# A change to a kernel

A Trainium2 kernel in raw Bass. Each change is traced through the code before it is run; then its result is given, and at the end why.

## The inputs

From the reference program:

~~~python
kernel_name = 'mk_sandwich_d1_jaxref_r8_84cd4a'
~~~

The reference program's inputs, by name, type and shape:

~~~text
L0_attn_x: float32 [8, 512, 128]
L0_attn_norm_g: float32 [128]
L0_attn_norm_b: float32 [128]
L0_attn_Wq: float32 [128, 1024]
L0_attn_Wkv: float32 [128, 2048]
L0_attn_q_scale: float32 [64]
L0_attn_k_scale: float32 [64]
L0_attn_null_kv: float32 [16, 4, 64]
L0_attn_Wout: float32 [1024, 128]
L0_ffn_weight: float32 [128, 128]
L0_ffn_bias: float32 [128]
~~~

## The kernel

This version passes the check below. Parts that the changes do not touch are left out, as marked.

~~~python
from contextlib import ExitStack
import concourse.bass as bass
from concourse import mybir
F32 = mybir.dt.float32
F32R = mybir.dt.float32r
ALU = mybir.AluOpType
ACT = mybir.ActivationFunctionType
AX = mybir.AxisListType
B, N, DIM = 8, 512, 128
H, DH, NNULL = 16, 64, 2
PAIRS = H // 2
TT = N // 128
KT = (N + NNULL + 127) // 128
KCOLS = KT * 128
# ... lines 15 to 18 left out
KEYS = N + NNULL
BOUND = 64.0
DIST = 384 + N + NNULL
EPS = 1e-5
Q0 = [max(0, 128 * kt - NNULL) for kt in range(KT)]
QN = [N - q for q in Q0]
PCOL = [sum(QN[:kt]) for kt in range(KT)]
PW = sum(QN)
CHUNKS = [(0,), (1,), (2, 3, 4)]
NC = len(CHUNKS)
CW = [sum(QN[kt] for kt in c) for c in CHUNKS]
# ... lines 30 to 36 stand in the diff
    if first:
        uses = [("wd", 0) if k[0] == "xd" else k for k in uses if k[0] not in ("y", "f")]
# ... lines 39 to 62 stand in the diff
    def __init__(self, b, first=False, last=False):
        self.b, self.first, self.last = b, first, last
        self.uses = bank_uses(first, last)
        if first:
            self.start, self.before = [len(u) for u in USES_PRO], USES_PRO
        else:
            self.start = [(b - 1) * len(loop) + (len(pro) + len(one)) for pro, one, loop in
                          zip(USES_PRO, bank_uses(True, False), bank_uses(False, False))]
            self.before = bank_uses(False, False)
        self.shift = PAIRS
    def _at(self, bank, key):
        if key in self.uses[bank]:
            return self.start[bank] + self.uses[bank].index(key)
        before = self.before[bank]
        return self.start[bank] - (len(before) - before.index((key[0], key[1] + self.shift)))
# ... lines 78 to 87 stand in the diff
        return slot(table, u, self.first, self.last)
    def ahead(self, v):
        return v < PAIRS or not self.last
    def behind(self, v):
        return v >= 0 or not self.first
    def pair(self, v):
        return self.b * PAIRS + v
class Prologue(Body):
# ... lines 96 to 101 stand in the diff
        self.b, self.first, self.last = B - 1, False, True
        self.uses, self.before, self.shift = USES_TAIL, last.uses, 0
        self.start = [s + len(u) for s, u in zip(last.start, last.uses)]
def every_batch(eng, prologue, body, tail):
    prologue(Prologue())
    body(Body(0, first=True))
    with eng.Fori(1, B - 1) as b:
        body(Body(b))
    body(Body(B - 1, last=True))
    tail(Tail())
def wait_apart(eng, sem, value, carrier):
    eng.wait_ge(sem, value)
    if not isinstance(value, int):
        eng.sem_inc(carrier, 1)
DVE_STEPS_PRO, DVE_STEPS_FIRST, DVE_STEPS_LOOP = 20, 30, 58
def layer(nc, ins, out):
# ... lines 118 to 120 left out
    with ExitStack() as ctx:
        def sb(name, shape, dt=F32):
            return ctx.enter_context(nc.sbuf_tensor(name, shape, dt))
# ... lines 124 to 133 left out
        w_q, w_k, w_v = (split(n, [128, H * DH]) for n in ("w_q", "w_k", "w_v"))
# ... lines 135 to 142 left out
        x_in = sb("x_in", [128, TT, DIM])
        x1 = sb("x1", [128, TT, DIM])
        stats, mv = sb("stats", [128, TT, 6]), sb("mv", [128, TT, 2])
        var, lnv, rstd = sb("var", [128, TT]), sb("lnv", [128, TT]), sb("rstd", [128, TT])
        fstats, fmv = sb("fstats", [128, TT, 6]), sb("fmv", [128, TT, 2])
        fvar, flnv, frstd = sb("fvar", [128, TT]), sb("flnv", [128, TT]), sb("frstd", [128, TT])
        xln, xn = sb("xln", [128, TT, DIM]), sb("xn", [128, TT, DIM])
        xlnT = split("xlnT", [128, KCOLS])
        xnT = split("xnT", [128, N])
        k_hi, k_lo = split("k", [128, PAIRS, KEYS])
        q_hi, q_lo = [[sb(f"q_{part}{s}", [128, N], F32R) for s in range(2)] for part in ("hi", "lo")]
        k_rows = sb("k_rows", [128, PAIRS * KEYS], F32R)
        q_rows = [sb(f"q_rows{s}", [128, N], F32R) for s in range(2)]
# ... lines 156 to 163 stand in the diff
        w_in = heads[:, 0:6, :].rearrange("p (w a) n -> p w (a n)", w=3)
        y_sb, u_sb, tmp = (sb(n, [128, TT, DIM]) for n in ("y_sb", "u_sb", "tmp"))
        amax, scl, rscl = sb("amax", [128, TT * 4]), sb("scl", [128, TT * 4]), sb("rscl", [128, TT * 4])
        g_x, g_s, g_h, g_y = (sb(n, [128, N]) for n in ("g_x", "g_s", "g_h", "g_y"))
        scale_rows, large = sb("scale_rows", [1, 2 * DH]), sb("large", [1, 1])
        is_large = sb("is_large", [1, 1], mybir.dt.int32)
        def flat(t):
# ... lines 171 to 174 left out
        ps_work = psum("ps_work", [128, 3, 512])
        consts_in, late_in = sem("consts_in"), sem("late_in")
        weights_in = [sem(f"weights_in{i}") for i in range(3)]
# ... lines 178 to 180 left out
        w_high, w_low = sem("w_high"), sem("w_low")
        work_filled = [sem(f"work_filled{i}") for i in range(3)]
        work_evacuated = [sem(f"work_evacuated{i}") for i in range(3)]
        x_high = [sem(f"x_high{k}") for k in range(2)]
        xn_split = sem("xn_split")
        squared, reduced, ss_ln, rooted = sem("squared"), sem("reduced"), sem("ss_ln"), sem("rooted")
# ... lines 187 to 201 left out
        qk_scaled = sem("qk_scaled")
# ... lines 203 to 230 left out
        HALF = [slice(0, DH), slice(DH, 128)]
        BIAS = [slice(0, PAD + 1), slice(DH, DH + PAD + 1)]
        block = ctx.enter_context(nc.Block())
        @block.sync
        def _(sp):
            x_t = x.rearrange("b (t p) d -> b p t d", p=128)
            out_t = out.rearrange("b (t p) d -> b p t d", p=128)
            def one(t, b):
                return t[bass.ds(b, 1)].rearrange("b p t d -> p (b t) d")
# ... lines 240 to 247 stand in the diff
            sp.dma_start(b_sb[:], norm_b.rearrange("(p a) -> p a", a=1)).then_inc(consts_in, 16)
            for rows in HALF:
                sp.dma_start(qs_sb[rows, :], q_scale.rearrange("(p a) -> p a", a=1)).then_inc(consts_in, 16)
                sp.dma_start(ks_sb[rows, :], k_scale.rearrange("(p a) -> p a", a=1)).then_inc(consts_in, 16)
            sp.dma_start(w_in[:, 2, :], wkv[:, 1024:2048]).then_inc(weights_in[2], 16)
            sp.dma_start(key_bias[:], c_bias).then_inc(late_in, 16)
            sp.dma_start(wf_sb[:], weight).then_inc(late_in, 16)
            sp.dma_start(bias_sb[:], bias.partition_broadcast(128)).then_inc(late_in, 16)
            null4 = null_kv.rearrange("(u a) (n c) d -> c n u a d", a=2, c=2)
            sp.wait_ge(cleared, 1)
            sp.dma_start(null_v[0:NNULL, :], null4[1].rearrange("n u a d -> n (u a) d")).then_inc(late_in, 16)
            sp.dma_start(wout_sb[:], wout.rearrange("(u p) n -> p u n", p=128)).then_inc(wout_in, 16)
            def search():
                nulls = null_kv.rearrange("h c (d a) -> h c d a", a=1)
                sp.dma_start(s_dist, c_dist).then_inc(s_dist_in, 16)
                def one_pair(b, u, i):
                    sp.dma_start(s_x[:], one(x_t, b)).then_inc(s_loaded, 16)
                    sp.dma_start(s_wq, wq[:, bass.ds(u * 128, 128)]).then_inc(s_loaded, 16)
                    sp.dma_start(s_wk, wkv[:, bass.ds(u * 128, 128)]).then_inc(s_loaded, 16)
                    for half in range(2):
                        for n in range(NNULL):
                            src = nulls[bass.ds(u * 2 + half, 1), 2 * n].rearrange("h d a -> (h d) a")
                            sp.dma_start(s_k[HALF[half], n:n + 1], src, allow_slow_non_contiguous=True) \
                                .then_inc(s_loaded, 16)
                    sp.dma_start(s_slopes, c_slopes[bass.ds(u * 2, 2)].partition_broadcast(128)).then_inc(s_loaded, 16)
                    sp.wait_ge(s_maxima, i + 1)
                    for half in range(2):
                        sp.dma_start(maxima[bass.ds(i, 1), half].rearrange("a (t p) -> p (a t)", p=128),
                                     s_neg[:, TT * half:TT * half + TT], allow_slow_non_contiguous=True).then_inc(s_stored, 16)
                each_pair(sp, one_pair)
                sp.wait_ge(s_stored, S_ROUNDS * 32)
            if_large(sp, search)
            def store(b):
                sp.dma_start(one(out_t, b), out_sb[:].rearrange("p (t d) -> p t d", d=DIM)).then_inc(out_stored, 16)
            def load_x1(b):
                sp.dma_start(x1[:], one(x_t, b)).then_inc(x1_loaded, 16)
            def prologue(c):
                load_x1(0)
            def body(c):
                if not c.last:
                    sp.wait_ge(normed, c.b * 2 + 1)
                    sp.dma_start(x_in[:], one(x_t, c.b + 1)).then_inc(x_loaded, 16)
                if not c.first:
                    sp.wait_ge(out_ready, c.b)
                    store(c.b - 1)
                    load_x1(c.b)
            def tail(c):
                sp.wait_ge(out_ready, B)
# ... lines 296 to 299 left out
        def _(pool):
# ... lines 301 to 314 left out
            def mask(c, u, j):
                for half in range(2):
# ... lines 317 to 321 left out
                    for kt in CHUNKS[j]:
                        if kt > 0:
                            width = min(128, QN[kt])
                            tk = p[:, PCOL[kt]:PCOL[kt] + width]
                            last = pool.affine_select(out=tk, in_=tk, compare_op=ALU.is_ge, fill=0.0,
# ... lines 327 to 338 left out
            def add_rest(c, u):
                for half in range(2):
                    p, a = probs[u % 2][half], added[u % 2][half]
                    pool.wait_ge(masked, c.pair(u) * 2 + half + 1)
                    for kt in range(2, KT):
                        at = Q0[kt] - Q0[1]
# ... lines 345 to 351 left out
            def set_rows(c, v):
                if not isinstance(c, Prologue):
                    wait_apart(pool, scored, (c.pair(v) - 1) * 2 * NC, pool_waited)
                with pool.If(large_flag > 0):
                    for half in range(2):
                        row = DH * half + MAX_ROW
                        pool.dma_start(q_rows[v % 2][row:row + 1, :], maxima[bass.ds(c.pair(v), 1), half]).then_inc(max_in, 16)
                    wait_apart(pool, max_in, c.pair(v) * 32 + 32, pool_waited)
# ... lines 360 to 377 left out
        def _(act):
            act.preload_act_table_set("natural_log_exp_and_others")
            def search():
                def one_pair(b, u, i):
                    for k in range(2):
# ... lines 383 to 385 left out
                        act.activation(rstd[:], lnv[:], ACT.Exp, scale=-0.5).then_inc(s_rstd, 1)
                    act.wait_ge(s_summed, i + 1)
                    act.activation(s_qr, ps_work[:, 2, :], ACT.Ln)
                    act.activation(s_kr[:, NNULL:NNULL + N], ps_heads[:], ACT.Ln)
                    act.activation(s_kr[:, 0:NNULL], ps_work[:, 0, 0:NNULL], ACT.Ln).then_inc(s_ln, 1)
                    act.wait_ge(s_ln, i * 3 + 3)
                    act.activation(s_qr, s_qr, ACT.Exp, scale=-0.5)
                    act.activation(s_kr, s_kr, ACT.Exp, scale=-0.5).then_inc(s_roots, 1)
                each_pair(act, one_pair)
            if_large(act, search)
            def exps(c, u, j):
                p0, v = PCOL[CHUNKS[j][0]], u % PAIRS
                for half in range(2):
                    k = (u * NC + j) * 2 + half
                    act.wait_ge(scored, c.b * (PAIRS * 2 * NC) + k + 1)
                    if j == 0 and half == 0 and c.behind(u - 2):
# ... lines 402 to 416 stand in the diff
                act.activation(r_s[:], ps_work[:, TURN, :], ACT.Ln).then_inc(work_evacuated[TURN], 1)
                act.wait_ge(work_evacuated[TURN], n + 1)
                act.activation(r_s[:], r_s[:], ACT.Exp, scale=-1.0).then_inc(root_ready, 1)
            def high_q(c, v):
                act.wait_ge(work_filled[TURN], c.n("qT", v) + 1)
                if not isinstance(c, Prologue):
                    act.wait_ge(scored, (c.pair(v) - 1) * 2 * NC)
                act.activation(q_hi[v % 2][:], ps_work[:, TURN, :], ACT.Copy, scale=qk_scale[:, 0:1]).then_inc(q_high, 1)
            def high_k(c, v):
                act.wait_ge(work_filled[TURN], c.n("kT", v) + 1)
                act.activation(k_hi[:, v % PAIRS, NNULL:NNULL + N], ps_work[:, TURN, :], ACT.Copy).then_inc(k_high, 1)
            def rstd_of(ready, k, v, ln, ln_done, dst, done):
# ... lines 429 to 431 left out
                act.activation(dst[:], ln[:], ACT.Exp, scale=-0.5).then_inc(done, 1)
            def high_x(c, k):
                n, bank = c.w("xT", k)
                act.wait_ge(work_filled[bank], n + 1)
                if k == 0:
                    act.activation(xlnT[0][:, NNULL:NNULL + N], ps_work[:, bank, :], ACT.Copy).then_inc(x_high[0], 1)
                else:
                    act.activation(xnT_f, ps_work[:, bank, :], ACT.Identity, bias=b_sb[:, 0:1], scale=g_sb[:, 0:1]) \
                        .then_inc(work_evacuated[bank], 1)
                    act.wait_ge(work_evacuated[bank], n + 1)
                    act.activation(xnT[0][:], xnT_f, ACT.Copy).then_inc(x_high[1], 1)
            def evacuate_work(c, uses):
                for what, t in uses:
                    if what == "xT":
                        high_x(c, t)
                    if what in ("v0", "v1") and t > 0:
                        n, bank = c.w(what, t)
                        cols = slice(0, 512) if what == "v0" else slice(512, 1024)
                        act.wait_ge(work_filled[bank], n + 1)
                        act.activation(v_sb[:, t, cols], ps_work[:, bank, :], ACT.Copy).then_inc(work_evacuated[bank], 1)
            def split_weights(k, parts):
                act.wait_ge(weights_in[k], 16)
                act.activation(parts[0][:], w_in[:, k, :], ACT.Copy).then_inc(w_high, 1)
# ... lines 455 to 462 stand in the diff
                act.activation(null_r[:], null_r[:], ACT.Exp, scale=-0.5).then_inc(null_r_ready, 1)
                act.wait_ge(cleared, 2)
# ... lines 465 to 477 stand in the diff
                for u in STEPS:
                    if c.behind(u - 1):
# ... lines 480 to 502 stand in the diff
                for k in range(3):
                    rstd_of(fvar_ready, (B - 1) * 3 + k, fvar, flnv, fvar_ln, frstd, frstd_ready)
            every_batch(act, prologue, body, tail)
        @block.tensor
        def _(pe):
            def search():
                def one_pair(b, u, i):
                    pe.wait_ge(s_turn, i + 1)
                    for k, src in enumerate((xln, xn)):
                        for t in range(TT):
                            mm = pe.transpose(ps_work[:, k, 128 * t:128 * t + 128], src[:, t, :], ident[:])
                    mm.then_inc(s_turned, 1)
                    pe.wait_ge(s_features, i + 1)
                    pe.matmul(ps_work[:, 0, :], s_wq, s_xnT, start=True, stop=True)
                    pe.matmul(ps_work[:, 1, :], s_wk, s_xT, start=True, stop=True).then_inc(s_projected, 1)
# ... lines 518 to 520 left out
                    pe.matmul(ps_work[:, 0, 0:NNULL], ones2[:], s_kr[:, 0:NNULL], start=True, stop=True).then_inc(s_summed, 1)
                    pe.wait_ge(s_operands, i + 1)
                    for half in range(2):
                        for t in range(TT):
                            n = half * TT + t
                            if n > 1:
                                pe.wait_ge(s_read, i * 2 * TT + n - 1)
                            q = s_q[HALF[half], 128 * t:128 * t + 128]
                            at = 2 * (n % 2)
# ... lines 530 to 535 left out
            def use_work(c, *key):
                n, bank = c.w(*key)
                if not (isinstance(n, int) and n < 1):
                    pe.wait_ge(work_evacuated[bank], n)
                return ps_work[:, bank, :]
            def filled(c, *key):
                return work_filled[c.w(*key)[1]]
            def product(out_, a, b_):
# ... lines 544 to 573 stand in the diff
                    at_keys = u * KEYS + 128 * kt
                    end = min(128 * kt + 128, KEYS)
                    tiles = [k_hi[:, u, 128 * kt:end], k_lo[:, u, 128 * kt:end],
                             k_hi[:, u, 128 * kt:end], k_rows[:, at_keys:at_keys + end - 128 * kt]]
                    parts = list(zip(tiles, (q_hi, q_hi, q_lo, q_rows), (HALF, HALF, HALF, BIAS)))
                    for n, (kk, qq, rows) in enumerate(parts):
                        for half in range(2):
                            o = ps_scores[0:end - 128 * kt, (k + half) % 4, at:at + QN[kt]]
                            mm = pe.matmul(o, kk[rows[half], :], qq[u % 2][rows[half], Q0[kt]:],
                                           start=(n == 0), stop=(n == len(parts) - 1))
                            if kt == CHUNKS[j][-1] and n == len(parts) - 1:
                                mm.then_inc(scored, 1)
                    at += QN[kt]
            def weigh(c, u):
# ... lines 588 to 591 left out
                for kt in range(KT):
                    for half in range(2):
                        h0 = DH * (2 * (u % PAIRS) + half)
                        mm = pe.matmul(ps_heads[HALF[half], Q0[kt]:], v_sb[:, kt, h0:h0 + DH],
                                       probs[u % 2][half][:, PCOL[kt]:PCOL[kt] + QN[kt]],
                                       start=(kt == 0), stop=(kt == KT - 1))
                mm.then_inc(weighted, 1)
            def sums(c, u):
                o = use_work(c, "sum", u)
                pe.wait_ge(summed, c.pair(u) * 2 + 2)
                for half in range(2):
                    pe.matmul(o[HALF[half], 0:Q0[1]], ones[:], probs[u % 2][half][:, 0:Q0[1]], start=True, stop=True)
                for half in range(2):
                    mm = pe.matmul(o[HALF[half], Q0[1]:], ones[:], added[u % 2][half][:], start=True, stop=True)
                mm.then_inc(work_filled[TURN], 1)
            def value_tile(c, half, t):
                o = use_work(c, f"v{half}", t)
                product(o, [p[:, 128 * t:128 * t + 128] for p in xlnT],
                        [w[:, 512 * half:512 * half + 512] for w in w_v]).then_inc(filled(c, f"v{half}", t), 1)
            def transposes(o, src, done):
                for t in range(TT):
                    mm = pe.transpose(o[:, 128 * t:128 * t + 128], src(t), ident[:])
                mm.then_inc(done, 1)
            def turn_x(c, b, k):
                src = (xln, xn)[k]
# ... lines 617 to 620 left out
            def add_out(o, t, pairs):
                for v in pairs:
                    mm = pe.matmul(o, heads[:, v, 128 * t:128 * t + 128], wout_sb[:, v, :],
                                   start=(v == 0), stop=(v == PAIRS - 1))
                return mm
            def project_out(c, k):
                pe.wait_ge(headed, c.pair(0))
                o = use_work(c, "y", k)
                for i in range(2):
                    mm = add_out(o[:, 128 * i:128 * i + 128], 2 * k + i, range(PAIRS))
                mm.then_inc(filled(c, "y", k), 1)
# ... lines 632 to 634 left out
            def linear(c):
                o = use_work(c, "f", 0)
                pe.wait_ge(work_evacuated[0], c.w("xd", 0)[0] + 1)
                for t in range(TT):
                    mm = pe.matmul(o[:, 128 * t:128 * t + 128], xdT[:, 128 * t:128 * t + 128], wdT[:],
                                   start=True, stop=True)
                mm.then_inc(filled(c, "f", 0), 1)
            def prologue(c):
                pe.wait_ge(consts_in, 16 * N_CONST)
                o = use_work(c, "null", 0)
                pe.wait_ge(null_ready, 1)
                pe.matmul(o[:, 0:PAIRS * NNULL], ones2[:], null_sq[:].rearrange("p u n -> p (u n)"),
# ... lines 647 to 659 stand in the diff
                pe.wait_ge(late_in, 16 * N_LATE)
            def fill(c, uses):
                for what, t in uses:
                    if what == "v0":
                        value_tile(c, 0, t)
                    if what == "v1":
                        value_tile(c, 1, t)
                    if what == "y":
                        project_out(c, t)
                    if what == "xd":
                        turn_xd(c, c.b - 1)
                    if what == "wd":
                        pe.wait_ge(wd_ready, 1)
                        pe.transpose(use_work(c, "wd", 0)[:, 0:128], wd_sb, ident[:]).then_inc(work_filled[0], 1)
                    if what == "f":
                        linear(c)
                    if what == "xT":
                        turn_x(c, c.b + 1, t)
            def body(c):
# ... lines 679 to 699 stand in the diff
                pe.wait_ge(headed, c.pair(PAIRS - 2))
                for t in range(TT):
                    add_out(ps_scores[:, t, 0:DIM], t, range(PAIRS - 2))
                weigh(c, PAIRS - 1)
                sums(c, PAIRS - 1)
                pe.wait_ge(headed, c.pair(PAIRS - 1))
                for t in range(TT):
                    add_out(ps_scores[:, t, 0:DIM], t, [PAIRS - 2])
                pe.wait_ge(headed, c.pair(PAIRS))
                for t in range(TT):
                    mm = add_out(ps_scores[:, t, 0:DIM], t, [PAIRS - 1])
                mm.then_inc(y_summed, 1)
# ... lines 712 to 715 left out
        def _(dve):
            own = Steps(dve, step, dve_waited)
            stepped, settle = own.stepped, own.settle
            def fetch(c, *key):
                n, bank = c.w(*key)
                dve.wait_ge(work_filled[bank], n + 1)
                return ps_work[:, bank, :]
            dve.wait_ge(scales_in, 32)
            dve.tensor_tensor(scale_rows[:, 0:DH], scale_rows[:, 0:DH], scale_rows[:, DH:2 * DH], ALU.mult).then_inc(found, 1)
            dve.wait_ge(found, 1)
            dve.tensor_reduce(large[:], scale_rows[:, 0:DH], AX.X, ALU.max, apply_absolute_value=True).then_inc(found, 1)
            dve.wait_ge(found, 2)
            dve.tensor_scalar(is_large[:], large[:], BOUND / SCALE, None, ALU.is_gt).then_inc(large_found, 1)
            def search():
# ... lines 730 to 733 left out
                def one_pair(b, u, i):
# ... lines 735 to 764 left out
                    for half in range(2):
                        for t in range(TT):
                            n = half * TT + t
                            dve.wait_ge(s_scored, i * 2 * TT + n + 1)
                            at = 2 * (n % 2)
# ... lines 770 to 779 left out
                dve.tensor_tensor(qk_scale[:], qs_sb[:], ks_sb[:], ALU.mult).then_inc(found, 1)
                dve.wait_ge(found, 3)
                dve.tensor_scalar(qk_scale[:], qk_scale[:], SCALE, None, ALU.mult).then_inc(found, 1)
# ... lines 783 to 795 left out
            def standardise(dst, src, agg, r):
                for t in range(TT):
                    last = dve.tensor_scalar(dst[:, t, :], src[:, t, :], agg[:, t, 0:1], r[:, t:t + 1],
# ... lines 799 to 811 left out
            def evacuate_x(c, k):
                mid = slice(NNULL, NNULL + N)
                if k == 0:
                    src = fetch(c, "xT", 0)
                    dve.wait_ge(x_high[0], c.b + 2)
                    dve.tensor_tensor(xlnT[1][:, mid], src, xlnT[0][:, mid], ALU.subtract).then_inc(evacuated(c, "xT", k), 1)
                else:
                    dve.wait_ge(x_high[1], c.b + 2)
                    dve.tensor_tensor(xnT[1][:], xnT_f, xnT[0][:], ALU.subtract).then_inc(xn_split, 1)
            def evacuate_v(c, half, t):
                cols = slice(512 * half, 512 * half + 512)
                src = fetch(c, f"v{half}", t)
                if t == 0:
                    ins_ = dve.tensor_tensor(v_sb[:, 0, cols], src, null_v[:, cols], ALU.add)
# ... lines 826 to 844 stand in the diff
                src = fetch(c, "kT", v)
                dve.wait_ge(k_high, c.pair(v) + 1)
                dve.tensor_tensor(k_lo[:, u, mid], src, k_hi[:, u, mid], ALU.subtract).then_inc(work_evacuated[TURN], 1)
            def split_q(c, v):
                s = v % 2
                src = fetch(c, "qT", v)
                dve.wait_ge(q_high, c.pair(v) + 1)
                dve.scalar_tensor_tensor(q_lo[s][:], src, qk_scale[:, 0:1], q_hi[s][:],
                                         ALU.mult, ALU.subtract).then_inc(work_evacuated[TURN], 1)
            def finish_heads(c, u):
                dve.wait_ge(root_ready, c.pair(u) + 1)
                dve.wait_ge(weighted, c.pair(u) + 1)
                dve.tensor_tensor(heads[:, u % PAIRS, :], ps_heads[:, :], r_s[:], ALU.mult).then_inc(headed, 1)
# ... lines 858 to 898 left out
            def finish_y(c, k):
                src = fetch(c, "y", k)
                dve.tensor_copy(flat(y_sb)[:, 256 * k:256 * k + 256], src[:, 0:256]).then_inc(evacuated(c, "y", k), 1)
                if k == 1:
                    for i in range(2):
                        n, bank = c.w("y", i)
# ... lines 905 to 921 left out
            def finish_f(c):
                n, bank = c.w("f", 0)
                dve.tensor_tensor(y_sb[:], fetch(c, "f", 0).rearrange("p (t d) -> p t d", d=DIM),
                                  bias_sb[:].rearrange("p (a d) -> p a d", a=1).to_broadcast([128, TT, DIM]),
                                  ALU.add).then_inc(work_evacuated[bank], 1)
                dve.wait_ge(work_evacuated[bank], n + 1)
# ... lines 928 to 933 left out
            def evacuate(c, uses, shared=False):
                for what, t in uses:
# ... lines 936 to 939 left out
                    if what == "xd":
                        dve.tensor_copy(xdT, fetch(c, "xd", 0)).then_inc(evacuated(c, "xd", 0), 1)
                    if what == "wd":
                        dve.tensor_copy(wdT[:], fetch(c, "wd", 0)[:, 0:128]).then_inc(evacuated(c, "wd", 0), 1)
                    if what == "f":
                        finish_f(c)
                    if what == "xT":
                        evacuate_x(c, t)
            def low_weights(k, parts):
                dve.wait_ge(w_high, k + 1)
                dve.tensor_tensor(parts[1][:], w_in[:, k, :], parts[0][:], ALU.subtract).then_inc(w_low, 1)
            def prologue(c):
                own.start(0)
                prep_stats(0)
                prep_xln(0)
# ... lines 955 to 968 stand in the diff
                dve.wait_ge(null_r_ready, 1)
                stepped(dve.scalar_tensor_tensor(null_sq[:], null_r[:], 1e12, null_k[:], ALU.min, ALU.mult))
                settle()
# ... lines 972 to 989 stand in the diff
                for u in STEPS:
                    if c.behind(u - 2):
# ... lines 992 to 1003 stand in the diff
                        if u == 2:
                            prep_xln(c.b + 1)
                    if c.first:
                        if u == 4:
                            quantise_scale(wf_sb[:], 128)
                        if u == 5:
                            quantise_round(128)
                    if not c.first:
# ... lines 1012 to 1117 left out
~~~

## The check

Each version is built for the chip and then run in the instruction-level simulator with its race detector on. The run must end, and the outputs must be finite and agree with the reference within bounds. A version can fail by a data race, a semaphore race, a deadlock, NaN or inf, wrong values, a read of memory that it has not written, or a refusal by the build. The simulator fills memory that was never written with NaN and refuses most reads of bytes that still belong to an earlier tile.

## Change 1, to the kernel above

~~~diff
--- before.py
+++ after.py
@@ -30,7 +30,7 @@
 STEPS = range(PAIRS)
 MIDDLE = {0: [("v0", 2)], 1: [("y", 0)], 2: [("v1", 0)], 3: [("v1", 2)], 4: [("v1", 4)], 5: [("xT", 1)], 6: [("xd", 0)],
           7: [("v0", 0)]}
-LATE = {0: [("v0", 3)], 1: [("y", 1)], 2: [("v1", 1)], 3: [("v1", 3)], 5: [("xT", 0)], 6: [("f", 0)], 7: [("v0", 1)]}
+LATE = {0: [("v0", 3)], 1: [("y", 1)], 2: [("v1", 1)], 3: [("v1", 3)], 4: [("xT", 0)], 6: [("f", 0)], 7: [("v0", 1)]}
 END = {0: [("v0", 4)]}
 def slot(table, u, first, last):
     uses = table.get(u, [])
@@ -39,24 +39,27 @@
     if last:
         uses = [k for k in uses if k[0] != "xT" and not (k[0] == "v0" and u == 7)]
     return uses
+def group_of(u):
+    return ("q", u + 2) if u % 2 == 0 else ("k", u + 3)
+def step_of(what, v):
+    return v - v % 2 - (2 if what == "q" else 3)
 def bank_uses(first, last):
     a, b, c = [], [], []
     for u in STEPS:
         if u + 1 < PAIRS or not last:
             c += [("qT", u + 1)]
+        if group_of(u)[1] < PAIRS or not last:
+            a += [("tok", u)]
         if u + 2 < PAIRS or not last:
-            a += [("q", u + 2)]
-            b += [("k", u + 2)]
-        if u + 1 < PAIRS or not last:
-            c += [("kT", u + 1)]
+            c += [("kT", u + 2)]
         a += slot(MIDDLE, u, first, last)
         b += slot(LATE, u, first, last) + slot(END, u, first, last)
         if u > 0 or not first:
             c += [("sum", u - 1)]
     return [a, b, c]
-USES_PRO = [[("xT", 1), ("q", PAIRS), ("q", PAIRS + 1)],
-            [("null", 0), ("xT", 0), ("k", PAIRS), ("k", PAIRS + 1)],
-            [("v0", 0), ("qT", PAIRS), ("kT", PAIRS), ("v0", 1)]]
+USES_PRO = [[("xT", 1), ("tok", 5), ("tok", 6), ("tok", 7)],
+            [("null", 0), ("xT", 0)],
+            [("kT", PAIRS), ("kT", PAIRS + 1), ("qT", PAIRS), ("v0", 0), ("v0", 1)]]
 USES_TAIL = [[("xd", 0)], [("f", 0)], [("sum", PAIRS - 1)]]
 TURN = 2
 class Body:
@@ -78,10 +81,11 @@
     def w(self, *key):
         bank = next(i for i, uses in enumerate(self.uses) if key in uses)
         return self._at(bank, key), bank
-    def q(self, v):
-        return self._at(0, ("q", v))
-    def k(self, v):
-        return self._at(1, ("k", v))
+    def tok(self, u):
+        return self._at(0, ("tok", u))
+    def late(self, u):
+        uses = [slot(LATE, s, self.first, self.last) + slot(END, s, self.first, self.last) for s in range(u)]
+        return self.start[1] + sum(len(x) for x in uses)
     def n(self, *key):
         return self._at(TURN, key)
     def place(self, table, u):
@@ -96,6 +100,8 @@
     def __init__(self):
         self.b, self.first, self.last = -1, False, False
         self.uses, self.start = USES_PRO, [0] * 3
+    def late(self, u):
+        return len(USES_PRO[1])
 class Tail(Body):
     def __init__(self):
         last = Body(B - 1, last=True)
@@ -156,8 +162,8 @@
         v_sb = sb("v_sb", [128, KT, H * DH])
         r_s = sb("r_s", [128, N])
         sq = sb("sq", [128, 2, N])
-        ss, ln_ss, r_qk = sb("ss", [128, 4 * TT]), sb("ln_ss", [128, 4 * TT]), sb("r_qk", [128, 4 * TT])
-        qn, kn = [[sb(f"{name}{s}", [128, N]) for s in range(2)] for name in ("qn", "kn")]
+        ss, ln_ss, r_tok = sb("ss", [128, 4 * TT]), sb("ln_ss", [128, 4 * TT]), sb("r_tok", [128, 4 * TT])
+        qn, kn = [sb(name, [128, TT, 256]) for name in ("qn", "kn")]
         probs = [[sb(f"probs{s}{h}", [128, PW]) for h in range(2)] for s in range(2)]
         added = [[sb(f"added{s}{h}", [128, QN[1]]) for h in range(2)] for s in range(2)]
         heads = sb("heads", [128, PAIRS, N])
@@ -240,8 +246,8 @@
             for i, t in enumerate((q_scale, k_scale)):
                 sp.dma_start(scale_rows[:, DH * i:DH * i + DH], t.rearrange("(a n) -> a n", a=1)).then_inc(scales_in, 16)
             sp.dma_start(x_in[:], one(x_t, 0)).then_inc(x_loaded, 16)
-            sp.dma_start(w_in[:, 0, :], wq).then_inc(weights_in[0], 16)
-            sp.dma_start(w_in[:, 1, :], wkv[:, 0:1024]).then_inc(weights_in[1], 16)
+            sp.dma_start(w_in[:, 0, :], wkv[:, 0:1024]).then_inc(weights_in[0], 16)
+            sp.dma_start(w_in[:, 1, :], wq).then_inc(weights_in[1], 16)
             sp.dma_start(ident[:], c_ident).then_inc(consts_in, 16)
             sp.dma_start(ones2[:], c_ones2).then_inc(consts_in, 16)
             sp.dma_start(g_sb[:], norm_g.rearrange("(p a) -> p a", a=1)).then_inc(consts_in, 16)
@@ -402,15 +408,14 @@
                         act.wait_ge(work_filled[TURN], c.n("sum", u - 2) + 1)
                     act.activation(probs[v % 2][half][:, p0:p0 + CW[j]], ps_scores[:, k % 4, 0:CW[j]], ACT.Exp,
                                    bias=key_bias[:, 2 * v + half:2 * v + half + 1]).then_inc(exped, 1)
-            def squares(c, v):
-                act.wait_ge(work_filled[0], c.q(v) + 1)
-                act.wait_ge(work_filled[1], c.k(v) + 1)
+            def squares(c, u):
+                act.wait_ge(work_filled[0], c.tok(u) + 1)
                 act.activation(sq[:], ps_work[:, 0:2, :], ACT.Square).then_inc(squared, 1)
-            def roots(c, v):
-                act.wait_ge(reduced, c.pair(v) + 1)
+            def roots(c, u):
+                act.wait_ge(reduced, c.pair(u) + 4)
                 act.activation(ln_ss[:], ss[:], ACT.Ln).then_inc(ss_ln, 1)
-                act.wait_ge(ss_ln, c.pair(v) + 1)
-                act.activation(r_qk[:], ln_ss[:], ACT.Exp, scale=-0.5).then_inc(rooted, 1)
+                act.wait_ge(ss_ln, c.pair(u) + 4)
+                act.activation(r_tok[:], ln_ss[:], ACT.Exp, scale=-0.5).then_inc(rooted, 1)
             def root_sum(c, v):
                 n = c.n("sum", v)
                 act.wait_ge(work_filled[TURN], n + 1)
@@ -455,8 +460,8 @@
             def prologue(c):
                 rstd_of(var_ready, 0, var, lnv, var_ln, rstd, rstd_ready)
                 rstd_of(var_ready, 1, var, lnv, var_ln, rstd, rstd_ready)
-                split_weights(0, w_q)
-                split_weights(1, w_k)
+                split_weights(0, w_k)
+                split_weights(1, w_q)
                 act.wait_ge(work_evacuated[1], c.w("null", 0)[0] + 1)
                 act.activation(null_r[:], null_sq[:], ACT.Ln).then_inc(null_ln, 1)
                 act.wait_ge(null_ln, 1)
@@ -465,13 +470,17 @@
                 act.wait_ge(consts_in, 16 * N_CONST)
                 high_x(c, 0)
                 high_x(c, 1)
+                squares(c, 5)
+                roots(c, 5)
+                high_k(c, PAIRS)
+                squares(c, 6)
+                roots(c, 6)
+                high_k(c, PAIRS + 1)
                 split_weights(2, w_v)
-                for v in (PAIRS, PAIRS + 1):
-                    squares(c, v)
-                    roots(c, v)
+                squares(c, 7)
+                roots(c, 7)
                 act.wait_ge(qk_scaled, 1)
                 high_q(c, PAIRS)
-                high_k(c, PAIRS)
                 act.wait_ge(late_in, 16 * N_LATE)
                 evacuate_work(c, [("v0", 1)])
             def body(c):
@@ -480,23 +489,23 @@
                         exps(c, u - 1, 2)
                     if c.ahead(u + 1):
                         high_q(c, u + 1)
+                    if c.ahead(group_of(u)[1]):
+                        squares(c, u)
+                    exps(c, u, 0)
+                    if c.ahead(group_of(u)[1]):
+                        roots(c, u)
                     if c.ahead(u + 2):
-                        squares(c, u + 2)
-                    exps(c, u, 0)
-                    if c.ahead(u + 2):
-                        roots(c, u + 2)
-                    if c.ahead(u + 1):
-                        high_k(c, u + 1)
+                        high_k(c, u + 2)
                     exps(c, u, 1)
+                    if c.behind(u - 1):
+                        root_sum(c, u - 1)
                     evacuate_work(c, c.place(MIDDLE, u))
                     if u in (1, 2) and not c.last:
                         rstd_of(var_ready, (c.b + 1) * 2 + u - 1, var, lnv, var_ln, rstd, rstd_ready)
                     if u in (2, 3, 7) and not c.first:
                         rstd_of(fvar_ready, (c.b - 1) * 3 + (2, 3, 7).index(u), fvar, flnv, fvar_ln, frstd, frstd_ready)
-                    if u == 5 and not c.last:
+                    if u == 4 and not c.last:
                         evacuate_work(c, c.place(LATE, u))
-                    if c.behind(u - 1):
-                        root_sum(c, u - 1)
             def tail(c):
                 exps(c, PAIRS - 1, 2)
                 root_sum(c, PAIRS - 1)
@@ -544,30 +553,29 @@
                 pe.matmul(out_, a[0], b_[0], start=True, stop=False)
                 pe.matmul(out_, a[0], b_[1], start=False, stop=False)
                 return pe.matmul(out_, a[1], b_[0], start=False, stop=True)
-            def project(c, v):
-                cols = slice(128 * (v % PAIRS), 128 * (v % PAIRS) + 128)
-                for what, weights, src, lead in (("q", w_q, xnT, 0), ("k", w_k, xlnT, NNULL)):
-                    o = use_work(c, what, v)
-                    if isinstance(c, Prologue):
-                        pe.wait_ge(w_low, 1 if what == "q" else 2)
-                    for t in range(TT):
-                        at = lead + 128 * t
-                        mm = product(o[:, 128 * t:128 * t + 128], [x_[:, at:at + 128] for x_ in src],
-                                     [w[:, cols] for w in weights])
-                    mm.then_inc(filled(c, what, v), 1)
+            def project(c, u):
+                what, v = group_of(u)
+                weights, src, lead = (w_q, xnT, 0) if what == "q" else (w_k, xlnT, NNULL)
+                cols = slice(128 * (v % PAIRS), 128 * (v % PAIRS) + 256)
+                if isinstance(c, Prologue) and u < 7:
+                    pe.wait_ge(w_low, 1 if what == "k" else 2)
+                use_work(c, "tok", u)
+                pe.wait_ge(work_evacuated[1], c.late(u))
+                for t in range(TT):
+                    at = lead + 128 * t
+                    o = ps_work[:, t // 2, 256 * (t % 2):256 * (t % 2) + 256]
+                    mm = product(o, [x_[:, at:at + 128] for x_ in src], [w[:, cols] for w in weights])
+                mm.then_inc(work_filled[0], 1)
             def turn(c, what, v):
-                src = (qn if what == "qT" else kn)[v % 2]
-                if what == "qT":
-                    pe.wait_ge(work_evacuated[0], c.q(v) + 1)
-                else:
-                    pe.wait_ge(work_evacuated[1], c.k(v) + 1)
-                transposes(use_work(c, what, v), lambda t: src[:, 128 * t:128 * t + 128], work_filled[TURN])
+                src, col = (qn if what == "qT" else kn), 128 * (v % 2)
+                pe.wait_ge(work_evacuated[0], c.tok(step_of(what[0], v)) + 1)
+                transposes(use_work(c, what, v), lambda t: src[:, t, col:col + 128], work_filled[TURN])
             def scores(c, u, j):
                 k = (u * NC + j) * 2
                 if not (c.first and k < 4):
                     pe.wait_ge(exped, c.b * (PAIRS * 2 * NC) + k - 2)
                 if j == 0:
-                    pe.wait_ge(work_evacuated[TURN], c.n("kT", u) + 1)
+                    pe.wait_ge(work_evacuated[TURN], c.n("qT", u) + 1)
                     pe.wait_ge(rows_set, c.pair(u) + 1)
                 at = 0
                 for kt in CHUNKS[j]:
@@ -647,13 +655,15 @@
                           start=True, stop=True).then_inc(work_filled[1], 1)
                 turn_x(c, 0, 0)
                 turn_x(c, 0, 1)
+                project(c, 5)
+                turn(c, "kT", PAIRS)
                 x_turned(c)
-                project(c, PAIRS)
+                project(c, 6)
+                turn(c, "kT", PAIRS + 1)
+                project(c, 7)
+                turn(c, "qT", PAIRS)
                 pe.wait_ge(w_low, 3)
                 value_tile(c, 0, 0)
-                project(c, PAIRS + 1)
-                turn(c, "qT", PAIRS)
-                turn(c, "kT", PAIRS)
                 value_tile(c, 0, 1)
                 pe.wait_ge(rows_in, 16 * N_ROWS)
                 pe.wait_ge(wout_in, 16)
@@ -679,21 +689,22 @@
                 for u in STEPS:
                     if c.ahead(u + 1):
                         turn(c, "qT", u + 1)
-                    if c.ahead(u + 2):
-                        if u + 2 == PAIRS:
+                    if c.ahead(group_of(u)[1]):
+                        if u == 6:
                             x_turned(c)
-                        project(c, u + 2)
+                        project(c, u)
                     scores(c, u, 0)
                     scores(c, u, 1)
-                    if c.ahead(u + 1):
-                        turn(c, "kT", u + 1)
+                    if c.ahead(u + 2):
+                        turn(c, "kT", u + 2)
                     if c.behind(u - 1):
                         weigh(c, u - 1)
+                        sums(c, u - 1)
                     fill(c, c.place(MIDDLE, u))
+                    if c.ahead(group_of(u)[1]):
+                        pe.wait_ge(work_evacuated[0], c.tok(u) + 1)
                     fill(c, c.place(LATE, u))
                     fill(c, c.place(END, u))
-                    if c.behind(u - 1):
-                        sums(c, u - 1)
                     scores(c, u, 2)
             def tail(c):
                 pe.wait_ge(exped, B * PAIRS * 2 * NC)
@@ -826,19 +837,20 @@
                 else:
                     ins_ = dve.tensor_copy(v_sb[:, t, cols], src)
                 ins_.then_inc(evacuated(c, f"v{half}", t), 1)
-            def reduce_squares(c, v):
-                dve.wait_ge(squared, c.pair(v) + 1)
+            def reduce_squares(c, u):
+                dve.wait_ge(squared, c.pair(u) + 4)
                 dve.tensor_reduce(ss[:], sq[:].rearrange("p w (g d) -> p (w g) d", d=DH), AX.X, ALU.add).then_inc(reduced, 1)
-            def normalise(c, what, v):
-                bank, dst, r = (0, qn, r_qk[:, 0:2 * TT]) if what == "q" else (1, kn, r_qk[:, 2 * TT:4 * TT])
-                src = fetch(c, what, v)
-                dve.wait_ge(rooted, c.pair(v) + 1)
-                if not isinstance(c, Prologue):
-                    dve.wait_ge(work_filled[TURN], c.n(what + "T", v - 2) + 1)
-                dve.scalar_tensor_tensor(dst[v % 2][:].rearrange("p (g d) -> p g d", d=DH),
-                                         r.rearrange("p (g d) -> p g d", d=1).to_broadcast([128, 2 * TT, DH]), 1e12,
-                                         src.rearrange("p (g d) -> p g d", d=DH), ALU.min, ALU.mult) \
-                    .then_inc(work_evacuated[bank], 1)
+            def normalise(c, u):
+                what, v = group_of(u)
+                fetch(c, "tok", u)
+                dve.wait_ge(rooted, c.pair(u) + 4)
+                if u == 7 or not isinstance(c, Prologue):
+                    dve.wait_ge(work_filled[TURN], c.n(what + "T", v - 1) + 1)
+                dst = qn if what == "q" else kn
+                dve.scalar_tensor_tensor(dst[:].rearrange("p t (g d) -> p (t g) d", d=DH),
+                                         r_tok[:].rearrange("p (g d) -> p g d", d=1).to_broadcast([128, 4 * TT, DH]), 1e12,
+                                         ps_work[:, 0:2, :].rearrange("p w (g d) -> p (w g) d", d=DH), ALU.min, ALU.mult) \
+                    .then_inc(work_evacuated[0], 1)
             def split_k(c, v):
                 u = v % PAIRS
                 mid = slice(NNULL, NNULL + N)
@@ -955,14 +967,14 @@
                 prep_xn(0)
                 dve.wait_ge(null_in, 64)
                 dve.tensor_tensor(null_sq[:], null_k[:], null_k[:], ALU.mult).then_inc(null_ready, 1)
-                low_weights(0, w_q)
+                low_weights(0, w_k)
                 src = fetch(c, "null", 0)[:, 0:PAIRS * NNULL]
                 dve.tensor_copy(null_sq[:].rearrange("p u n -> p (u n)"), src).then_inc(work_evacuated[1], 1)
                 dve.wait_ge(cleared, 2)
                 dve.wait_ge(consts_in, 16 * N_CONST)
                 evacuate_x(c, 0)
                 evacuate_x(c, 1)
-                low_weights(1, w_k)
+                low_weights(1, w_q)
                 stepped(dve.tensor_tensor(qk_scale[:], qs_sb[:], ks_sb[:], ALU.mult))
                 settle()
                 dve.tensor_scalar(qk_scale[:], qk_scale[:], SCALE, None, ALU.mult).then_inc(qk_scaled, 1)
@@ -972,18 +984,19 @@
                 stepped(dve.tensor_copy(k_hi[:, :, 0:NNULL], null_sq[:]))
                 settle()
                 stepped(dve.tensor_tensor(k_lo[:, :, 0:NNULL], null_sq[:], k_hi[:, :, 0:NNULL], ALU.subtract))
+                reduce_squares(c, 5)
+                normalise(c, 5)
+                split_k(c, PAIRS)
+                reduce_squares(c, 6)
+                normalise(c, 6)
+                split_k(c, PAIRS + 1)
                 low_weights(2, w_v)
-                reduce_squares(c, PAIRS)
-                normalise(c, "q", PAIRS)
-                normalise(c, "k", PAIRS)
+                reduce_squares(c, 7)
+                normalise(c, 7)
+                dve.wait_ge(qk_scaled, 1)
+                split_q(c, PAIRS)
                 dve.wait_ge(late_in, 16 * N_LATE)
                 evacuate_v(c, 0, 0)
-                reduce_squares(c, PAIRS + 1)
-                normalise(c, "q", PAIRS + 1)
-                normalise(c, "k", PAIRS + 1)
-                dve.wait_ge(qk_scaled, 1)
-                split_q(c, PAIRS)
-                split_k(c, PAIRS)
                 own.check(DVE_STEPS_PRO)
             def body(c):
                 own.start(DVE_STEPS_PRO if c.first else (c.b - 1) * DVE_STEPS_LOOP + (DVE_STEPS_PRO + DVE_STEPS_FIRST))
@@ -992,12 +1005,11 @@
                         finish_heads(c, u - 2)
                     if c.ahead(u + 1):
                         split_q(c, u + 1)
+                    if c.ahead(group_of(u)[1]):
+                        reduce_squares(c, u)
+                        normalise(c, u)
                     if c.ahead(u + 2):
-                        reduce_squares(c, u + 2)
-                        normalise(c, "q", u + 2)
-                        normalise(c, "k", u + 2)
-                    if c.ahead(u + 1):
-                        split_k(c, u + 1)
+                        split_k(c, u + 2)
                     if not c.last:
                         if u == 1:
                             prep_stats(c.b + 1)
~~~

### Trace

1. The diff, in order.
- LATE moves ("xT",0) from step 5 to step 4.
- group_of/step_of are added. bank_uses puts one ("tok",u) in bank 0, removes bank 1's k uses, and moves kT to u+2. USES_PRO is rewritten.
- Body.tok and Body.late replace q and k. Prologue.late returns 2.
- r_tok replaces r_qk. qn and kn become single [128,4,256] buffers.
- w_in slots 0 and 1 swap between wq and wk. split_weights and low_weights follow.
- squares uses tok counts, and roots pair counts with offset +4. Their order on ACT changes, and root_sum moves ahead of MIDDLE.
- project fills banks 0 and 1 for two pairs of q or of k. turn reads a column half. scores waits on qT.
- The PE prologue and body are reordered: sums comes right after weigh, and a tok wait stands before LATE.
- DVE: reduce_squares/normalise are done once per step, and split_k(u+2).

2. Shapes. Token tile t goes to bank t//2, columns 256*(t%2), so four tiles of 256 fill two banks exactly, each matmul inside one bank. `"p w (g d) -> p (w g) d"` gives 16 groups of 64, qn viewed as `(t g)` gives 16, and r_tok has 4*TT=16. The orders agree (t*4+g). There is one PSUM input. SBUF for qn and kn stays 16 KiB per partition in all.

3. Groups. u=0: q 2,3. u=1: k 4,5. u=2: q 4,5. u=5: k 8,9. u=6: q 8,9. u=7: k 10,11. The first v is always even, so `128 * (v % 2)` selects the right half, and v%8 is at most 6, so 256 columns fit. step_of inverts this: kT3 gives -1, kT4 gives 1, qT1 gives -2.

4. Prologue counts. Bank 0 is xT1=0, tok5=1, tok6=2, tok7=3. Project(5) waits evacuated[0]>=1 (ACT's xT1) and evacuated[1]>=2 (null, xT0). The second covers xlnT's low half, and its high half through x_high. w_low>=1 is now w_k. Project(6) follows x_turned and w_low>=2. TURN is kT8, kT9, qT8, v0 0, v0 1, the PE order.

5. Do the prologue engines block one another? ACT squares(5), roots(5), high_k(8) meet DVE reduce, normalise, split_k(8) and PE turn kT8. Project(6) needs evacuated[0]>=2 from normalise(5). kT9 needs TURN evacuated>=1. normalise(7) waits kT9 filled, index 1, value 2, which PE issues before project(7). w_v's split follows high_k(9) on ACT, and its low part follows split_k(9) on DVE. Everything proceeds.

6. squared/reduced/rooted: pair(5) in the prologue is -3, so the wait is 1; u=7 gives 3; body u=0 gives 4. There are eight per non-last batch and the offsets match. sq is rewritten only after tok fill, hence after the previous normalise. r_tok is rewritten after `reduced`, which DVE issues behind the previous normalise.

7. First body: turn qT1 waits evacuated[0]>=3: start 4, less (4-2), plus 1. Project(0) waits n=4. scores(0,0) waits TURN at 5-(5-2)+1=3, which also covers kT8 and kT9. For b>=1 the lookup in the previous table counts from its end; the ends tok6, xd/wd, tok7, v0 and qT8, kT9, sum6 are alike for first and middle bodies.

8. Single-buffered kn: can normalise(1) wait forever? It waits for kT3, issued by PE at step 1 after project(1) and scores(1,0/1). kT3 needs the evacuation of qT2, and split_q(2) precedes normalise(1) on DVE. scores(1,1) needs exped>=6, from exps(0,2), the first ACT work of step 1. No cycle. For qn, normalise(0) waits for qT1, issued before project(0).

9. Bank 1 has no tok count of its own. Before project, `late(u)` counts every LATE/END use of earlier steps: late(1)=2+2 in the first body (v0 3, v0 4). After it, PE waits `work_evacuated[0], c.tok(u) + 1` before LATE. END comes later. MIDDLE uses bank 0 and waits by its own index. ACT and DVE reads of tok are ordered by reduced and rooted.

10. Moving xT0 to step 4: does it destroy xlnT under a reader? Batch b's last readers are project(3) and v1 4, in MIDDLE step 4, ahead of turn_x on PE. ACT and DVE overwrite only after that fill, and the tensor engine page has matmuls complete in program order. Project(5) waits late(5), which includes xT0. xln is prepared at DVE step 2. ACT's branch moved to u==4 accordingly. For q, the last reader project(4) precedes xT1 at step 5, and x_turned stands before project(6).

11. sums(u-1) now precedes MIDDLE. Heads hazard: project_out("y",0/1) at step 1 reads heads of the last batch, and finish_heads(0) rewrites pair 0 at DVE step 2. Formerly sums(0) stood behind both y fills, so root_ready ordered them; that cover is gone. DVE's finish_y fetches y0 and y1, both step 1 uses. Project(2) waits late(2), which counts y1, and DVE's reduce_squares(2) needs project(2), so the fetch must precede it. The exact DVE body lines for evacuation are left out; evacuation at the end of step 1 puts finish_heads(0) behind it.

12. r_s: root_sum(u-1) overwrites it at step u after the sum fill. That fill waits for kT(u+2)'s evacuation, which DVE issues behind finish_heads(u-2). In the last batch at u=6 and 7 there is no kT; at u=6, qT7's evacuation by split_q serves. At u=7 weigh's left-out head waits would decide, since ps_heads is a single buffer.

13. Last batch: toks 5, 6, 7 vanish. At step 5 project formerly waited for v1 4 before weigh(4). What covers v1 4 now? ACT copies that tile at step 4 MIDDLE, ahead of exps(4,2) on the strict FIFO ScalarE queue. scores(5,1) waits exped up to exps(4,2) and stands before weigh(4). FIFO issue alone is not completion, but exps(4,2)'s increment fires at its own completion, behind that copy in the pipe. weigh's own waits are left out.

14. Can sums before MIDDLE lock? summed comes from Pool after masks of pair u-1, which need exps(u-1,2), early in ACT step u. ACT has also issued exps(u,0) and exps(u,1) before root_sum. scores(u,2) still follows sums as before. The Pool body order is left out, and nothing printed closes a cycle.

15. k_hi overwrites: pair 0 for the next batch at step 6, pair 1 at step 7, behind kT fills that follow scores 0 and 1 on PE. k_high counts start with 8 and 9 giving 1 and 2, then kT2 gives 3. These match.

16. Weighing: the counts, layouts and cross-batch lookups agree, and no certain fault appears. The riskiest new access is bank 1 shared under bank 0's count, closed by `pe.wait_ge(work_evacuated[1], c.late(u))` and the tok wait before LATE. The lesser risk is the moved sums with respect to left-out DVE, Pool and weigh lines. The forecast is a pass.

Verdict before the run: it passes the check (chance of passing: 77 in 100).

### Result

The version passed the check. It also gave the right result on a Trainium2 chip.

## Why change 1 passed

A near version read memory that it had not written, or went out of bounds:

~~~text
RuntimeError: Attempt to read data for sbuf tensor w_k_lo (id: 13) accessed memory that's uninitialized
~~~

From that version to this one:

~~~diff
--- before.py
+++ after.py
@@ -247,6 +247,6 @@
                 sp.dma_start(scale_rows[:, DH * i:DH * i + DH], t.rearrange("(a n) -> a n", a=1)).then_inc(scales_in, 16)
             sp.dma_start(x_in[:], one(x_t, 0)).then_inc(x_loaded, 16)
-            sp.dma_start(w_in[:, 0, :], wq).then_inc(weights_in[0], 16)
-            sp.dma_start(w_in[:, 1, :], wkv[:, 0:1024]).then_inc(weights_in[1], 16)
+            sp.dma_start(w_in[:, 0, :], wkv[:, 0:1024]).then_inc(weights_in[0], 16)
+            sp.dma_start(w_in[:, 1, :], wq).then_inc(weights_in[1], 16)
             sp.dma_start(ident[:], c_ident).then_inc(consts_in, 16)
             sp.dma_start(ones2[:], c_ones2).then_inc(consts_in, 16)
@@ -461,6 +461,6 @@
                 rstd_of(var_ready, 0, var, lnv, var_ln, rstd, rstd_ready)
                 rstd_of(var_ready, 1, var, lnv, var_ln, rstd, rstd_ready)
-                split_weights(0, w_q)
-                split_weights(1, w_k)
+                split_weights(0, w_k)
+                split_weights(1, w_q)
                 act.wait_ge(work_evacuated[1], c.w("null", 0)[0] + 1)
                 act.activation(null_r[:], null_sq[:], ACT.Ln).then_inc(null_ln, 1)
@@ -968,5 +968,5 @@
                 dve.wait_ge(null_in, 64)
                 dve.tensor_tensor(null_sq[:], null_k[:], null_k[:], ALU.mult).then_inc(null_ready, 1)
-                low_weights(0, w_q)
+                low_weights(0, w_k)
                 src = fetch(c, "null", 0)[:, 0:PAIRS * NNULL]
                 dve.tensor_copy(null_sq[:].rearrange("p u n -> p (u n)"), src).then_inc(work_evacuated[1], 1)
@@ -975,5 +975,5 @@
                 evacuate_x(c, 0)
                 evacuate_x(c, 1)
-                low_weights(1, w_k)
+                low_weights(1, w_q)
                 stepped(dve.tensor_tensor(qk_scale[:], qs_sb[:], ks_sb[:], ALU.mult))
                 settle()
~~~

The easiest place to break is the first projection of the prologue. `project(c, 5)` now comes first, and `group_of(5)` makes it a k group, so its products read both halves of `w_k`. Its weight guard is `pe.wait_ge(w_low, 1 if what == "k" else 2)`. A count names no tensor: value 1 means whichever `low_weights` call DVE finished first.

Here that call is `low_weights(0, w_k)`. It waits for `w_high` 1, which comes from `split_weights(0, w_k)`. That in turn waits for `weights_in[0]`, now raised by the DMA of `wkv[:, 0:1024]` into slot 0. Value 2 stands for `w_q`, which `project(c, 6)` needs.

The near version kept the old order in those lines. `low_weights(0, w_q)` met the k wait, while `low_weights(1, w_k)` stood behind `evacuate_x(c, 0)` and `evacuate_x(c, 1)`. The other waits of `project(c, 5)` do not cover that write, so PE read the low half early: "sbuf tensor w_k_lo (id: 13) accessed memory that's uninitialized".

In the kernel before the change q was projected first, with `1 if what == "q" else 2`, which matched `w_q` in slot 0. The rule comes from the code and the message. This version passed the simulator and gave the right result on a chip; the near version on a chip is not run.

The trace in hindsight. The forecast was right. Step 4 decided the weight order with "w_low>=1 is now w_k", which is true. It did not follow the chain through `low_weights`, `split_weights` and the DMA, and step 16 named bank 1 as the riskiest access instead.

Step 2 is false: "stays 16 KiB per partition in all". Each of `qn` and `kn` is 4 * 256 * 4 = 4096 bytes per partition, 8 KiB together; the four old tiles of 2048 bytes also made 8 KiB.

Steps 11, 12, 13 and 14 leaned in part on left-out DVE, `weigh` or Pool lines. The pass in simulator and on chip shows no failure from the earlier `sums` or from `r_s` at step 7 of the last batch.

To carry over. When a change reorders which operand is consumed first under a shared counting semaphore, follow each wait value back through every producer on the way (here DVE low half, ACT high half, DMA slot) and check that the value stands for the tensor now read.
